# A change to a kernel

A Trainium2 kernel in Tile. Each change is traced through the code before it is run; then its result is given, and at the end why.

## The inputs

From the reference program:

~~~python
kernel_name = 'mk_seq_preln_d1_jaxref_r4_1d669d'
~~~

The reference program's inputs, by name, type and shape:

~~~text
L0_attn_x: float32 [8, 1024, 256]
L0_attn_ln_g: float32 [256]
L0_attn_ln_b: float32 [256]
L0_attn_W_in: float32 [256, 1024]
L0_attn_conv_w: float32 [512, 1, 4]
L0_attn_conv_b: float32 [512]
L0_attn_W_xproj: float32 [512, 96]
L0_attn_W_dt: float32 [64, 512]
L0_attn_b_dt: float32 [512]
L0_attn_A_log: float32 [512, 16]
L0_attn_D_param: float32 [512]
L0_attn_W_out: float32 [512, 256]
L0_ffn_Wg: float32 [256, 8]
L0_ffn_bg: float32 [8]
L0_ffn_W1: float32 [8, 256, 512]
L0_ffn_b1: float32 [8, 512]
L0_ffn_W2: float32 [8, 512, 256]
L0_ffn_b2: float32 [8, 256]
L0_ffn_gamma: float32 [256]
L0_ffn_beta: float32 [256]
~~~

## The kernel

This version passes the check below. Lines that stand in the diff are not repeated here, as marked.

~~~python
from contextlib import ExitStack
import concourse.bass as bass
import concourse.tile as tile
from concourse import mybir
# ... lines 5 to 10 stand in the diff
ALU = mybir.AluOpType
AX = mybir.AxisListType
PSUM = bass.MemoryType.PSUM
DRAM = bass.MemoryType.DRAM
B, L, DM = 8, 1024, 256
NTOK = B * L
DI = 512
NS = 16
DTR = 64
NE = 8
FF = 512
TC = 256
NCH = L // TC
NTT = NTOK // 128
EPS = 1e-5
MT = 256
NMT = (2 * NTOK + NE * (MT - 1)) // MT
RW = 260
WROW = 2308
NROW = NMT * MT
@with_exitstack
def tile_mamba_moe(
    ctx: ExitStack,
    tc: tile.TileContext,
    x, ln_g, ln_b, W_in, conv_w, conv_b, W_xproj, W_dt, b_dt, A_log, D_param, W_out,
    Wg, bg, b2, gamma, beta, wpack,
    c_ident, c_mask, c_su, c_dest, c_k33, c_desc, c_pcol, c_eidx,
    out,
):
    nc = tc.nc
    ve, se, ge, pe = nc.vector, nc.scalar, nc.gpsimd, nc.tensor
    dram = ctx.enter_context(tc.tile_pool(name="dram", bufs=1, space=DRAM))
    x1_d = dram.tile([NTOK, DM], F32, name="x1_d")
    xb_d = dram.tile([NTOK, DM], F32, name="xb_d")
    c_d = dram.tile([NS, NTOK], F32, name="c_d")
    xs_d = dram.tile([NROW, RW], F32, name="xs_d")
    o_d = dram.tile([2 * NTOK, DM], F32, name="o_d")
    keep = ctx.enter_context(tc.tile_pool(name="keep", bufs=1))
    ident = keep.tile([128, 128], F32, name="ident")
    nc.sync.dma_start(ident, c_ident)
    su = keep.tile([128, 128], F32, name="su")
    nc.sync.dma_start(su, c_su)
    ones = keep.tile([128, 128], F32, name="ones")
    ge.memset(ones, 1.0)
    mhalf = keep.tile([128, 16], F32, name="mhalf")
    ge.memset(mhalf, -0.5)
    rc = keep.tile([128, NE], F32, name="rc")
    ve.memset(rc, 0.0)
    desc = keep.tile([128, NE], F32, name="desc")
    nc.sync.dma_start(desc, c_desc)
    dest = keep.tile([128, 2, NTT], I32, name="dest")
    nc.sync.dma_start(dest, c_dest)
    eidx = keep.tile([128, NE], F32, name="eidx")
    nc.sync.dma_start(eidx, c_eidx)
    pcol = keep.tile([128, 1], F32, name="pcol")
    nc.sync.dma_start(pcol, c_pcol)
    k33 = keep.tile([128, 33], F32, name="k33")
    nc.sync.dma_start(k33, c_k33)
    alloc = keep.tile([128, NE], F32, name="alloc")
    ve.memset(alloc, 0.0)
    p0 = keep.tile([128, NE], F32, name="p0")
    ve.memset(p0, 0.0)
    tot = keep.tile([128, 1], F32, name="tot")
    ve.memset(tot, 0.0)
    pex = keep.tile([128, 1], F32, name="pex")
    ve.memset(pex, 0.0)
    def rstd(dst, var, tmp, n):
        ve.tensor_scalar(tmp, var, EPS, None, ALU.add)
        ge.tensor_tensor(dst, tmp, mhalf[:, :n], ALU.pow)
    with ExitStack() as p1:
        cst = p1.enter_context(tc.tile_pool(name="cst", bufs=1))
# ... lines 82 to 99 stand in the diff
            ve.tensor_tensor(wil, wi, wih.bitcast(F32), ALU.subtract)
            wd = ld.tile([128, DI], F32, name="wd")
            nc.sync.dma_start(wd[0:64], W_dt)
            nc.sync.dma_start(wd[64:128], W_dt)
            ve.tensor_copy(wdh, wd)
            ve.tensor_tensor(wdl, wd, wdh.bitcast(F32), ALU.subtract)
        wx = cst.tile([128, 4, 96], F32, name="wx")
        nc.sync.dma_start(wx, W_xproj.rearrange("(k p) f -> p k f", p=128))
        wo = cst.tile([128, 4, DM], F32, name="wo")
        nc.sync.dma_start(wo, W_out.rearrange("(k p) f -> p k f", p=128))
        wg = cst.tile([128, 2, NE], F32, name="wg")
        nc.sync.dma_start(wg, Wg.rearrange("(k p) f -> p k f", p=128))
        bgs = cst.tile([128, NE], F32, name="bgs")
        nc.sync.dma_start(bgs, bg.partition_broadcast(128))
        cw = cst.tile([128, 4, 4], F32, name="cw")
        nc.sync.dma_start(cw, conv_w.rearrange("(k p) o f -> p k (o f)", p=128))
        cb = cst.tile([128, 4], F32, name="cb")
        nc.sync.dma_start(cb, conv_b.rearrange("(k p) -> p k", p=128))
        bdt = cst.tile([128, 4], F32, name="bdt")
        nc.sync.dma_start(bdt, b_dt.rearrange("(k p) -> p k", p=128))
        dp = cst.tile([128, 4], F32, name="dp")
        nc.sync.dma_start(dp, D_param.rearrange("(k p) -> p k", p=128))
        lg = cst.tile([128, 2], F32, name="lg")
        nc.sync.dma_start(lg, ln_g.rearrange("(k p) -> p k", p=128))
        lb = cst.tile([128, 2], F32, name="lb")
# ... lines 125 to 134 stand in the diff
        nc.sync.dma_start(
            xs_d.rearrange("(r p) c -> p r c", p=128),
            patt.unsqueeze(1).broadcast_to([128, NROW // 128, RW]),
# ... lines 138 to 187 stand in the diff
                    ch = (pr * 2 + j) * 128
                    n = 0
                    for k in range(2):
# ... lines 191 to 301 stand in the diff
            f = F.pop(c)
            g = sb1.tile([128, 4, TC], F32, name="g")
            for d in range(4):
                ve.scalar_tensor_tensor(g[:, d, :], f["u"][:, d, :], dp[:, d : d + 1], f["ys"][d // 2][:, d % 2, :], ALU.mult, ALU.add)
            ve.tensor_tensor(g, g, f["sz"], ALU.mult)
            yield
            po = psm.tile([128, 2, DM], F32, name="pm")
# ... lines 309 to 314 stand in the diff
            bn = sb2.tile([128, 2, 6], F32, name="bn2")
# ... lines 316 to 324 stand in the diff
            nc.sync.dma_start(xb_d[T0 : T0 + TC, :].rearrange("(i p) d -> p i d", p=128), xb)
            yield
            tp = psm.tile([128, 2, TC], F32, name="pm")
# ... lines 328 to 333 stand in the diff
            pl = psm.tile([128, 2, NE], F32, name="pm")
# ... lines 335 to 340 stand in the diff
            yield
            if q == NCH - 1:
                yield from route(b)
        def route(b):
            lgt = LG.pop(b)
            S8 = [128, 8, NE]
            O = sb1.tile([128, 2, 8, NE], F32, name="O")
            lw = sb1.tile(S8, F32, name="lw")
            t8 = sb1.tile(S8, F32, name="t8")
            mx = sb1.tile([128, 4, 8], F32, name="mx")
            db = desc.unsqueeze(1).broadcast_to(S8)
            cur = lgt
            for k in range(2):
                ve.tensor_reduce(mx[:, k, :], cur, AX.X, ALU.max)
                ve.tensor_tensor(t8, cur, mx[:, k, :].unsqueeze(2).broadcast_to(S8), ALU.is_equal)
                ve.tensor_tensor(t8, t8, db, ALU.mult)
                ve.tensor_reduce(mx[:, 2, :], t8, AX.X, ALU.max)
                ve.tensor_tensor(O[:, k], t8, mx[:, 2, :].unsqueeze(2).broadcast_to(S8), ALU.is_equal)
                if k == 0:
                    ve.tensor_scalar(t8, O[:, 0], -1.0, 1.0, ALU.mult, ALU.add)
                    ve.tensor_tensor(lw, lgt, t8, ALU.mult)
                    ve.scalar_tensor_tensor(lw, O[:, 0], -3.0e38, lw, ALU.mult, ALU.add)
                    cur = lw
            gt = sb1.tile([128, 3, 8], F32, name="gt")
            ve.tensor_tensor(gt[:, 2, :], mx[:, 1, :], mx[:, 0, :], ALU.subtract)
            se.activation(gt[:, 2, :], gt[:, 2, :], AF.Exp)
            ve.tensor_scalar(gt[:, 1, :], gt[:, 2, :], 1.0, None, ALU.add)
            ve.reciprocal(gt[:, 0, :], gt[:, 1, :])
            ve.tensor_tensor(gt[:, 1, :], gt[:, 0, :], gt[:, 2, :], ALU.mult)
            yield
            ve.tensor_tensor(t8, O[:, 0], O[:, 1], ALU.add)
            pp = psm.tile([128, 2, 8, NE], F32, name="pm")
            t8f = t8.rearrange("p i e -> p (i e)")
            pe.matmul(pp[:, 0].rearrange("p i e -> p (i e)"), su, t8f, start=True, stop=True)
            pe.matmul(pp[:, 1].rearrange("p i e -> p (i e)"), ones, t8f, start=True, stop=True)
            cs = sb1.tile([128, NE, 8], F32, name="cs")
            for e in range(NE):
                ve.tensor_tensor_scan(cs[:, e, :], ones[:, 0:8], pp[:, 1, :, e], rc[:, e : e + 1], ALU.mult, ALU.add)
            csv = cs.rearrange("p e i -> p i e")
            ve.tensor_tensor(lw, csv, pp[:, 1], ALU.subtract)
            ve.tensor_tensor(lw, lw, pp[:, 0], ALU.add)
            ve.tensor_copy(rc, cs[:, :, 7])
            yield
            pk = sb1.tile([128, NE, 33], F32, name="pk")
            v = sb1.tile([128, 8, NE], F32, name="v")
            S33 = [128, NE, 33]
            ve.tensor_tensor(pk, rc.unsqueeze(2).broadcast_to(S33), k33.unsqueeze(1).broadcast_to(S33), ALU.is_gt)
            ve.tensor_reduce(v[:, 0, :], pk, AX.X, ALU.add)
            ve.tensor_tensor(v[:, 1, :], v[:, 0, :], alloc, ALU.subtract)
            ve.tensor_tensor_scan(v[:, 2, :], ones[:, 0:NE], v[:, 1, :], tot, ALU.mult, ALU.add)
            ve.tensor_tensor(v[:, 3, :], v[:, 2, :], v[:, 1, :], ALU.subtract)
            ve.tensor_tensor(v[:, 4, :], v[:, 3, :], alloc, ALU.subtract)
            ve.tensor_scalar(v[:, 4, :], v[:, 4, :], float(MT), None, ALU.mult)
            ve.tensor_scalar(v[:, 5, :], alloc, float(MT), None, ALU.mult)
            ve.tensor_tensor(v[:, 6, :], v[:, 4, :], p0, ALU.subtract)
            O2 = sb1.tile(S8, F32, name="O2")
            ve.tensor_tensor(O2, lw, v[:, 5, :].unsqueeze(1).broadcast_to(S8), ALU.is_ge)
            ve.tensor_tensor(O2, O2, v[:, 6, :].unsqueeze(1).broadcast_to(S8), ALU.mult)
            ve.tensor_tensor(O2, O2, p0.unsqueeze(1).broadcast_to(S8), ALU.add)
            ve.tensor_tensor(lw, lw, O2, ALU.add)
            ve.tensor_scalar(v[:, 7, :], v[:, 1, :], 0.0, None, ALU.is_gt)
            ve.tensor_tensor(v[:, 7, :], v[:, 7, :], v[:, 6, :], ALU.mult)
            ve.tensor_tensor(p0, p0, v[:, 7, :], ALU.add)
            ve.tensor_copy(alloc, v[:, 0, :])
            ve.tensor_copy(tot, v[:, 2, NE - 1 : NE])
            ve.tensor_scalar(v[:, 5, :], v[:, 3, :], pcol, None, ALU.is_le)
            ve.tensor_scalar(v[:, 6, :], v[:, 2, :], pcol, None, ALU.is_gt)
            ve.tensor_tensor(v[:, 5, :], v[:, 5, :], v[:, 6, :], ALU.mult)
            ve.tensor_tensor(v[:, 5, :], v[:, 5, :], eidx, ALU.mult)
            ve.tensor_reduce(v[:, 6, 0:1], v[:, 5, :], AX.X, ALU.add)
            ve.tensor_tensor(pex, pex, v[:, 6, 0:1], ALU.add)
            pos = sb1.tile([128, 2, 8], F32, name="pos")
            for k in range(2):
                ve.tensor_tensor(t8, O[:, k], lw, ALU.mult)
                ve.tensor_reduce(pos[:, k, :], t8, AX.X, ALU.add)
            posi = sb2.tile([128, 2, 8], I32, name="posi")
            ve.tensor_copy(posi, pos)
            yield
            for i in range(8):
                row = sb2.tile([128, 2, RW], F32, name="row")
                r0 = b * L + i * 128
                for k in range(2):
                    nc.sync.dma_start(row[:, k, 0:DM], xb_d[r0 : r0 + 128, :])
                ve.memset(row[:, :, 258:260], 0.0)
                ve.tensor_copy(row[:, :, 256:257].bitcast(I32), dest[:, :, b * 8 + i : b * 8 + i + 1])
                ve.tensor_copy(row[:, :, 257:258], gt[:, 0:2, i : i + 1])
                for k in range(2):
                    ge.indirect_dma_start(
                        xs_d, bass.IndirectOffsetOnAxis(ap=posi[:, k, i : i + 1].bitcast(U32), axis=0),
                        row[:, k, :], None,
                    )
# ... lines 432 to 460 stand in the diff
        m3 = p2.enter_context(tc.tile_pool(name="m3", bufs=3))
        q1 = p2.enter_context(tc.tile_pool(name="q1", bufs=2, space=PSUM))
        gam = m1.tile([128, DM], F32, name="gam")
        nc.sync.dma_start(gam, gamma.partition_broadcast(128))
        bet = m1.tile([128, DM], F32, name="bet")
        nc.sync.dma_start(bet, beta.partition_broadcast(128))
        dg = m1.tile([128, 128], F32, name="dg")
        ve.tensor_scalar(dg, ident, pex, None, ALU.mult)
        pw = q1.tile([128, 128], F32, name="pt")
        pe.matmul(pw, ones, dg, start=True, stop=True)
        wf = m1.tile([128, 128], F32, name="wf")
        ve.tensor_scalar(wf, pw, 128.0, pcol, ALU.mult, ALU.add)
        widx = m1.tile([128, 128], I32, name="widx")
        ve.tensor_copy(widx, wf)
        for j in range(NMT):
            wpk = m2.tile([128, WROW], F32, name="wpk")
            ge.indirect_dma_start(wpk, None, wpack, bass.IndirectOffsetOnAxis(ap=widx[:, j : j + 1].bitcast(U32), axis=0))
            xs2 = m3.tile([128, 2, RW], F32, name="xs2")
            nc.sync.dma_start(xs2, xs_d[j * MT : (j + 1) * MT, :].rearrange("(h p) c -> p h c", p=128))
            whi = m2.tile([128, 2048], F32R, name="whi")
            wlo = m2.tile([128, 2048], F32R, name="wlo")
            se.copy(whi, wpk[:, 0:2048])
            ve.tensor_tensor(wlo, wpk[:, 0:2048], whi.bitcast(F32), ALU.subtract)
            pt = q1.tile([128, 2, MT], F32, name="pt")
            for h in range(2):
                for k in range(2):
                    pe.transpose(pt[:, k, h * 128 : (h + 1) * 128], xs2[:, h, k * 128 : (k + 1) * 128], ident)
            xh = m2.tile([128, 2, MT], F32R, name="xh")
            xl = m2.tile([128, 2, MT], F32R, name="xl")
            se.copy(xh, pt)
            ve.tensor_tensor(xl, pt, xh.bitcast(F32), ALU.subtract)
            hf = m2.tile([128, 4, MT], F32, name="hf")
            for f2 in range(2):
                ph = q1.tile([128, 2, MT], F32, name="ph")
                for jj in range(2):
                    fo = (f2 * 2 + jj) * 128
                    n = 0
                    for k in range(2):
                        for w_, x_ in ((wlo, xh), (whi, xl), (whi, xh)):
                            pe.matmul(ph[:, jj, :], w_[:, k * 512 + fo : k * 512 + fo + 128], x_[:, k, :], start=(n == 0), stop=(n == 5))
                            n += 1
                    se.activation(hf[:, f2 * 2 + jj, :], ph[:, jj, :], AF.Relu, bias=wpk[:, 2048 + f2 * 2 + jj : 2049 + f2 * 2 + jj])
            hhi = m2.tile([128, 4, MT], F32R, name="hhi")
            hlo = m2.tile([128, 4, MT], F32R, name="hlo")
            ve.tensor_copy(hhi, hf)
            ve.tensor_tensor(hlo, hf, hhi.bitcast(F32), ALU.subtract)
            po = q1.tile([128, 2, DM], F32, name="po")
            ob = m3.tile([128, 2, DM], F32, name="ob")
            for h in range(2):
                n = 0
                for k in range(4):
                    for h_, w_ in ((hlo, whi), (hhi, wlo), (hhi, whi)):
                        pe.matmul(po[:, h, :], h_[:, k, h * 128 : (h + 1) * 128], w_[:, 1024 + k * 256 : 1280 + k * 256], start=(n == 0), stop=(n == 11))
                        n += 1
                ve.tensor_tensor(ob[:, h, :], po[:, h, :], wpk[:, 2052:2308], ALU.add)
                ge.tensor_scalar(ob[:, h, :], ob[:, h, :], xs2[:, h, 257:258], None, ALU.mult)
                ge.indirect_dma_start(
                    o_d, bass.IndirectOffsetOnAxis(ap=xs2[:, h, 256:257].bitcast(U32), axis=0),
                    ob[:, h, :], None, bounds_check=2 * NTOK - 1, oob_is_err=False,
                )
        for i in range(NTT // 2):
            r = slice(i * 256, i * 256 + 256)
            r2 = slice(NTOK + i * 256, NTOK + i * 256 + 256)
            ld = [m2.tile([128, 2, DM], F32, name=f"ld{k}") for k in range(4)]
            for t, s_ in zip(ld, (o_d[r, :], o_d[r2, :], xb_d[r, :], x1_d[r, :])):
                nc.sync.dma_start(t, s_.rearrange("(i p) d -> p i d", p=128))
            y = m2.tile([128, 2, DM], F32, name="y")
            ve.tensor_tensor(y, ld[0], ld[1], ALU.add)
            ve.tensor_tensor(y, y, ld[2], ALU.add)
            bn = m2.tile([128, 2, 6], F32, name="bn3")
            mv = m2.tile([128, 2, 2], F32, name="mv3")
            for h in range(2):
                ve.bn_stats(bn[:, h, :], y[:, h, :])
                ve.bn_aggr(mv[:, h, :], bn[:, h, :])
            sc = m2.tile([128, 2, 2], F32, name="sc3")
            rstd(sc[:, 0, :], mv[:, :, 1], sc[:, 1, :], 2)
            for h in range(2):
                ve.tensor_scalar(y[:, h, :], y[:, h, :], mv[:, h, 0:1], sc[:, 0, h : h + 1], ALU.subtract, ALU.mult)
            S2 = [128, 2, DM]
            ge.tensor_tensor(y, y, gam.unsqueeze(1).broadcast_to(S2), ALU.mult)
            ge.tensor_tensor(ld[3], ld[3], bet.unsqueeze(1).broadcast_to(S2), ALU.add)
            ve.tensor_tensor(y, y, ld[3], ALU.add)
            nc.sync.dma_start(out.rearrange("b l d -> (b l) d")[r, :].rearrange("(i p) d -> p i d", p=128), y)
_NAMES = {
    "x": "L0_attn_x", "ln_g": "L0_attn_ln_g", "ln_b": "L0_attn_ln_b", "W_in": "L0_attn_W_in",
    "conv_w": "L0_attn_conv_w", "conv_b": "L0_attn_conv_b", "W_xproj": "L0_attn_W_xproj",
    "W_dt": "L0_attn_W_dt", "b_dt": "L0_attn_b_dt", "A_log": "L0_attn_A_log",
    "D_param": "L0_attn_D_param", "W_out": "L0_attn_W_out", "Wg": "L0_ffn_Wg", "bg": "L0_ffn_bg",
    "b2": "L0_ffn_b2", "gamma": "L0_ffn_gamma", "beta": "L0_ffn_beta",
}
def kernel(**inputs):
    import numpy as np
    import concourse.bacc as bacc
    from concourse.bass_utils import run_bass_kernel_spmd
    arrs = {k: np.ascontiguousarray(inputs[v]) for k, v in _NAMES.items()}
    W1 = np.asarray(inputs["L0_ffn_W1"]).reshape(NE, 2, 128, FF).transpose(0, 2, 1, 3).reshape(NE, 128, 1024)
    W2 = np.asarray(inputs["L0_ffn_W2"]).reshape(NE, 4, 128, DM).transpose(0, 2, 1, 3).reshape(NE, 128, 1024)
    b1 = np.asarray(inputs["L0_ffn_b1"]).reshape(NE, 4, 128).transpose(0, 2, 1)
    b2r = np.broadcast_to(np.asarray(inputs["L0_ffn_b2"])[:, None, :], (NE, 128, DM))
    arrs["wpack"] = np.ascontiguousarray(np.concatenate([W1, W2, b1, b2r], axis=2).reshape(NE * 128, WROW))
# ... lines 561 to 567 stand in the diff
    arrs["c_k33"] = np.broadcast_to(np.arange(33, dtype=f) * MT, (128, 33)).copy()
    arrs["c_desc"] = np.broadcast_to(NE - np.arange(NE, dtype=f), (128, NE)).copy()
    arrs["c_pcol"] = p[:, None].astype(f)
    arrs["c_eidx"] = np.broadcast_to(np.arange(NE, dtype=f), (128, NE)).copy()
    nc = bacc.Bacc("TRN2", target_bir_lowering=False, num_devices=1)
    feed, args = {}, {}
    for k, a in arrs.items():
        feed["in_" + k] = a
        args[k] = nc.dram_tensor("in_" + k, a.shape, mybir.dt.from_np(a.dtype), kind="ExternalInput").ap()
    args["out"] = nc.dram_tensor("out_0_dram", (B, L, DM), F32, kind="ExternalOutput").ap()
    with tile.TileContext(nc) as tc:
        tile_mamba_moe(tc, **args)
    r = run_bass_kernel_spmd(nc, [feed], core_ids=[0])
    return r.results[0]["out_0_dram"]
~~~

## The check

Each version is built for the chip and then run in the instruction-level simulator with its race detector on. The run must end, and the outputs must be finite and agree with the reference within bounds. A version can fail by a data race, a semaphore race, a deadlock, NaN or inf, wrong values, a read of memory that it has not written, or a refusal by the build. The simulator fills memory that was never written with NaN and refuses most reads of bytes that still belong to an earlier tile. Tile gives a tile its slot at its first write; tiles of one tag take their slots in the order in which the code first writes them, while other ready work may be reordered; a deadlock over slots is found when the kernel is built.

## Change 1, to the kernel above

~~~diff
--- before.py
+++ after.py
@@ -5,6 +5,7 @@
 from concourse._compat import with_exitstack
 F32 = mybir.dt.float32
 F32R = mybir.dt.float32r
+BF16 = mybir.dt.bfloat16
 I32 = mybir.dt.int32
 U32 = mybir.dt.uint32
 AF = mybir.ActivationFunctionType
@@ -82,18 +83,21 @@
         sb1 = p1.enter_context(tc.tile_pool(name="sb1", bufs=1))
         sb2 = p1.enter_context(tc.tile_pool(name="sb2", bufs=2))
         sb3 = p1.enter_context(tc.tile_pool(name="sb3", bufs=3))
+        wdp = p1.enter_context(tc.tile_pool(name="wdp", bufs=3, space=DRAM))
         psb = p1.enter_context(tc.tile_pool(name="psb", bufs=2, space=PSUM))
         psy = p1.enter_context(tc.tile_pool(name="psy", bufs=1, space=PSUM))
         psm = p1.enter_context(tc.tile_pool(name="psm", bufs=2, space=PSUM))
-        identr = cst.tile([128, 128], F32R, name="identr")
-        ve.tensor_copy(identr, ident)
-        mask = cst.tile([128, 32], F32, name="mask")
-        nc.sync.dma_start(mask, c_mask)
+        identb = cst.tile([128, 128], BF16, name="identb")
+        ve.tensor_copy(identb, ident)
+        mask = cst.tile([128, 16, 4], BF16, name="mask")
         wih = cst.tile([128, 2, 2 * DI], F32R, name="wih")
         wil = cst.tile([128, 2, 2 * DI], F32R, name="wil")
         wdh = cst.tile([128, DI], F32R, name="wdh")
         wdl = cst.tile([128, DI], F32R, name="wdl")
         with tc.tile_pool(name="ld", bufs=1) as ld:
+            mf = ld.tile([128, 16], F32, name="mf")
+            nc.sync.dma_start(mf, c_mask)
+            ve.tensor_copy(mask, mf.unsqueeze(2).broadcast_to([128, 16, 4]))
             wi = ld.tile([128, 2, 2 * DI], F32, name="wi")
             nc.sync.dma_start(wi, W_in.rearrange("(k p) f -> p k f", p=128))
             ve.tensor_copy(wih, wi)
@@ -125,10 +129,10 @@
         nc.sync.dma_start(lb, ln_b.rearrange("(k p) -> p k", p=128))
         Aneg = cst.tile([128, 4, NS], F32, name="Aneg")
         nc.sync.dma_start(Aneg, A_log.rearrange("(k p) f -> p k f", p=128))
-        se.preload_act_table_set("natural_log_exp_and_others")
         se.activation(Aneg, Aneg, AF.Exp)
         ve.tensor_scalar(Aneg, Aneg, -1.0, None, ALU.mult)
         st = cst.tile([128, 4, NS], F32, name="st")
+        xin = cst.tile([128, 4, TC + 3], F32, name="xin")
         patt = cst.tile([128, RW], F32, name="patt")
         ve.memset(patt, 0.0)
         ve.memset(patt[:, 256:257].bitcast(I32), 2 * NTOK)
@@ -138,50 +142,55 @@
         )
         F = {}
         LG = {}
-        prev_xin = [None]
         def front(c):
             b, q = divmod(c, NCH)
             T0 = c * TC
             xt = sb2.tile([128, 2, DM], F32, name="xt")
             nc.sync.dma_start(xt, x[b, q * TC : (q + 1) * TC, :].rearrange("(i p) d -> p i d", p=128))
+            yield
             bn = sb2.tile([128, 2, 6], F32, name="bn")
             mv = sb2.tile([128, 2, 2], F32, name="mv")
             for i in range(2):
                 ve.bn_stats(bn[:, i, :], xt[:, i, :])
+            for i in range(2):
                 ve.bn_aggr(mv[:, i, :], bn[:, i, :])
             sc = sb2.tile([128, 6, 2], F32, name="sc")
             rstd(sc[:, 0, :], mv[:, :, 1], sc[:, 1, :], 2)
+            yield
             ve.tensor_tensor(sc[:, 1, :], sc[:, 0, :], sc[:, 0, :], ALU.mult)
             ve.tensor_tensor(sc[:, 1, :], sc[:, 1, :], mv[:, :, 1], ALU.mult)
-            rstd(sc[:, 2, :], sc[:, 1, :], sc[:, 3, :], 2)
-            ve.tensor_tensor(sc[:, 2, :], sc[:, 2, :], sc[:, 0, :], ALU.mult)
             ve.tensor_scalar(sc[:, 4, :], sc[:, 0, :], 1.0, None, ALU.add)
             ve.tensor_tensor(sc[:, 5, :], sc[:, 0, :], mv[:, :, 0], ALU.mult)
-            hn = sb1.tile([128, 2, DM], F32, name="hn")
+            rstd(sc[:, 2, :], sc[:, 1, :], sc[:, 3, :], 2)
             xs = sb3.tile([128, 2, DM], F32, name="xs")
             for i in range(2):
-                ve.tensor_scalar(hn[:, i, :], xt[:, i, :], mv[:, i, 0:1], sc[:, 2, i : i + 1], ALU.subtract, ALU.mult)
                 ve.tensor_scalar(xs[:, i, :], xt[:, i, :], sc[:, 4, i : i + 1], sc[:, 5, i : i + 1], ALU.mult, ALU.subtract)
             yield
+            ve.tensor_tensor(sc[:, 2, :], sc[:, 2, :], sc[:, 0, :], ALU.mult)
+            for i in range(2):
+                ve.tensor_scalar(xt[:, i, :], xt[:, i, :], mv[:, i, 0:1], sc[:, 2, i : i + 1], ALU.subtract, ALU.mult)
+            yield
             tp = psm.tile([128, 2, TC], F32, name="pm")
             for i in range(2):
                 for k in range(2):
-                    pe.transpose(tp[:, k, i * 128 : (i + 1) * 128], hn[:, i, k * 128 : (k + 1) * 128], ident)
+                    pe.transpose(tp[:, k, i * 128 : (i + 1) * 128], xt[:, i, k * 128 : (k + 1) * 128], ident)
+            yield
             hT = sb1.tile([128, 2, TC], F32, name="hT")
             for k in range(2):
                 se.activation(hT[:, k, :], tp[:, k, :], AF.Identity, scale=lg[:, k : k + 1], bias=lb[:, k : k + 1])
             hh = sb1.tile([128, 2, TC], F32R, name="hh")
             hl = sb1.tile([128, 2, TC], F32R, name="hl")
+            yield
             ve.tensor_copy(hh, hT)
             ve.tensor_tensor(hl, hT, hh.bitcast(F32), ALU.subtract)
-            yield
-            xin = sb2.tile([128, 4, TC + 3], F32, name="xin")
-            sz = sb2.tile([128, 4, TC], F32, name="sz")
             if q == 0:
                 ve.memset(xin[:, :, 0:3], 0.0)
             else:
-                ve.tensor_copy(xin[:, :, 0:3], prev_xin[0][:, :, TC : TC + 3])
-            prev_xin[0] = xin
+                ve.tensor_copy(xin[:, :, 0:3], xin[:, :, TC : TC + 3])
+            yield
+            usz = sb2.tile([128, 8, TC], F32, name="usz")
+            u = usz[:, 0:4, :]
+            pend = []
             for pr in range(4):
                 pm = psm.tile([128, 2, TC], F32, name="pm")
                 for j in range(2):
@@ -191,111 +200,151 @@
                         for w_, h_ in ((wil, hh), (wih, hl), (wih, hh)):
                             pe.matmul(pm[:, j, :], w_[:, k, ch : ch + 128], h_[:, k, :], start=(n == 0), stop=(n == 5))
                             n += 1
+                yield
                 if pr < 2:
                     se.copy(xin[:, 2 * pr : 2 * pr + 2, 3:], pm)
                 else:
-                    se.activation(sz[:, 2 * pr - 4 : 2 * pr - 2, :], pm, AF.Silu)
-                yield
-            u = sb2.tile([128, 4, TC], F32, name="u")
-            for d in range(4):
-                ve.tensor_scalar(u[:, d, :], xin[:, d, 0:TC], cw[:, d, 0:1], cb[:, d : d + 1], ALU.mult, ALU.add)
-                for t in range(1, 4):
-                    ve.scalar_tensor_tensor(u[:, d, :], xin[:, d, t : t + TC], cw[:, d, t : t + 1], u[:, d, :], ALU.mult, ALU.add)
-                yield
-            se.activation(u, u, AF.Silu)
+                    se.copy(usz[:, 2 * pr : 2 * pr + 2, :], pm)
+                if pr >= 1:
+                    for d in (2 * pr - 2, 2 * pr - 1) if pr < 3 else ():
+                        ve.tensor_scalar(u[:, d, :], xin[:, d, 0:TC], cw[:, d, 0:1], cb[:, d : d + 1], ALU.mult, ALU.add)
+                        for t in range(1, 4):
+                            ve.scalar_tensor_tensor(u[:, d, :], xin[:, d, t : t + TC], cw[:, d, t : t + 1], u[:, d, :], ALU.mult, ALU.add)
+            yield
+            se.activation(usz, usz, AF.Silu)
             se.preload_act_table_set("natural_log_exp_and_others")
             yield
             px = psm.tile([128, 2 * TC], F32, name="pm")
             for k in range(4):
                 pe.matmul(px[0:96, 0:TC], wx[:, k, :], u[:, k, :], start=(k == 0), stop=(k == 3))
+            yield
             dts = sb1.tile([128, TC], F32R, name="dts")
             se.copy(dts[0:64], px[0:64, 0:TC])
-            ve.tensor_tensor(dts[64:128], px[0:64, 0:TC], dts[0:64].bitcast(F32), ALU.subtract)
             bc = sb1.tile([128, TC], F32, name="bc")
             se.copy(bc[64:96], px[64:96, 0:TC])
             nc.sync.dma_start(c_d[:, T0 : T0 + TC], bc[80:96])
-            bhl = sb1.tile([128, 8, 2, 2, 32], F32R, name="bhl")
-            bs = bc[64:80].rearrange("p (b t) -> p b t", t=32)
-            for p in range(2):
-                ve.tensor_copy(bhl[64:80, :, p, 0, :], bs)
-                ve.tensor_tensor(bhl[64:80, :, p, 1, :], bs, bhl[64:80, :, p, 0, :].bitcast(F32), ALU.subtract)
+            ve.tensor_tensor(dts[64:128], px[0:64, 0:TC], dts[0:64].bitcast(F32), ALU.subtract)
             yield
             delta = sb2.tile([128, 4, TC], F32, name="delta")
+            w = sb1.tile([128, 4, TC], F32, name="w")
             for pr in range(2):
                 pm = psm.tile([128, 2, TC], F32, name="pm")
                 for j in range(2):
                     d = pr * 2 + j
                     pe.matmul(pm[:, j, :], wdl[:, d * 128 : (d + 1) * 128], dts, start=True, stop=False)
                     pe.matmul(pm[:, j, :], wdh[:, d * 128 : (d + 1) * 128], dts, start=False, stop=True)
+                yield
+                for j in range(2):
+                    d = pr * 2 + j
                     se.activation(delta[:, d, :], pm[:, j, :], AF.Identity, bias=bdt[:, d : d + 1])
-            w = sb1.tile([128, 4, TC], F32, name="w")
+            yield
             ve.tensor_scalar(w, delta, 40.0, None, ALU.min)
+            bhl = sb1.tile([128, 16, 8, 16], BF16, name="bhl")
+            bq = bc[64:80].rearrange("p (k t) -> p k t", t=16)
+            br = sb1.tile([128, 16, 16], F32, name="br")
+            b3 = [16, 16, 3, 16]
+            ve.tensor_copy(bhl[64:80, :, 0:7:3, :], bq.unsqueeze(2).broadcast_to(b3))
+            ve.tensor_tensor(br[64:80], bq, bhl[64:80, :, 0, :], ALU.subtract)
+            ve.tensor_copy(bhl[64:80, :, 1:8:3, :], br[64:80].unsqueeze(2).broadcast_to(b3))
+            b2_ = [16, 16, 2, 16]
+            ve.tensor_tensor(
+                bhl[64:80, :, 2:6:3, :], br[64:80].unsqueeze(2).broadcast_to(b2_), bhl[64:80, :, 1:2, :].broadcast_to(b2_), ALU.subtract
+            )
+            yield
             se.activation(w, w, AF.Exp)
             se.activation(w, w, AF.Ln, bias=1.0)
+            pb = psm.tile([128, 16, NS], F32, name="pm")
+            for tb in range(16):
+                pe.matmul(pb[:, tb, :], bhl[64:80, tb].rearrange("p c t -> p (c t)"), identb[64:80, 64:80], start=True, stop=True)
+            b4 = sb2.tile([128, 16, NS], BF16, name="b4")
+            yield
             ve.tensor_tensor(delta, delta, w, ALU.max)
-            yield
-            ve.tensor_tensor(w, delta, u, ALU.mult)
-            wt = sb1.tile([128, 2, 2, DI], F32R, name="wt")
+            ge.tensor_tensor(w, delta, u, ALU.mult)
+            se.copy(b4, pb)
+            yield
+            wt = sb1.tile([128, 3, 2, DI], BF16, name="wt")
+            wr = sb1.tile([128, DI], F32, name="wr")
+            w_d = wdp.tile([3, TC, DI], BF16, name="w_d")
             for i in range(2):
                 pm = psm.tile([128, DI], F32, name="pm")
                 for d in range(4):
                     pe.transpose(pm[:, d * 128 : (d + 1) * 128], w[:, d, i * 128 : (i + 1) * 128], ident)
+                yield
                 se.copy(wt[:, 0, i, :], pm)
-                ve.tensor_tensor(wt[:, 1, i, :], pm, wt[:, 0, i, :].bitcast(F32), ALU.subtract)
-            w4 = sb2.tile([128, 4, 2, DI], F32R, name="w4")
-            for p in range(2):
-                for q2 in range(2):
-                    r0 = (2 * p + q2) * 32
-                    for j in range(4):
-                        nc.sync.dma_start(w4[r0 : r0 + 32, j].bitcast(F32), wt[32 * j : 32 * j + 32, p].bitcast(F32))
-            pb = psm.tile([128, 8, NS], F32, name="pm")
-            for tb in range(8):
-                pe.matmul(pb[:, tb, :], bhl[64:80, tb].rearrange("p a b t -> p (a b t)"), identr[64:80, 64:80], start=True, stop=True)
-            b4 = sb2.tile([128, 8, NS], F32, name="b4")
-            se.copy(b4, pb)
-            F[c] = dict(u=u, sz=sz, delta=delta, w4=w4, b4=b4, xs=xs)
-            yield
-        def scan_pieces(c):
-            b, q = divmod(c, NCH)
+                ve.tensor_tensor(wr, pm, wt[:, 0, i, :], ALU.subtract)
+                yield
+                se.copy(wt[:, 1, i, :], wr)
+                ve.tensor_tensor(wt[:, 2, i, :], wr, wt[:, 1, i, :], ALU.subtract)
+                for p in range(3):
+                    nc.sync.dma_start(w_d[p, i * 128 : (i + 1) * 128, :], wt[:, p, i, :])
+            yield
+            w4 = sb2.tile([128, 16, DI], BF16, name="w4")
+            for cc in range(8):
+                nc.sync.dma_start(w4[16 * cc : 16 * cc + 16], w_d[cc // 3].rearrange("(k t) d -> t k d", t=16))
+            F[c] = dict(u=u, sz=usz[:, 4:8, :], delta=delta, w4=w4, b4=b4, xs=xs)
+            yield
+        P = {}
+        def pc(i):
+            c, r = divmod(i, 16)
+            return c, r // 4, r % 4
+        def stA(i):
+            c, nq, d = pc(i)
+            a = sb3.tile([128, 4, TC], F32, name="a")
+            for k in range(4):
+                n = nq * 4 + k
+                se.activation(a[:, k, :], F[c]["delta"][:, d, :], AF.Exp, scale=Aneg[:, d, n : n + 1])
+            P[i] = dict(a=a)
+        def stR(i):
+            c, nq, d = pc(i)
             T0 = c * TC
+            n0 = nq * 4
+            cbc = sb2.tile([128, 4, TC], F32, name="cbc")
+            nc.sync.dma_start(cbc, c_d[n0 : n0 + 4, T0 : T0 + TC].partition_broadcast(128))
+            R = sb2.tile([128, 16, 16, 4], BF16, name="R")
+            RS = [128, 16, 16, 4]
+            ve.tensor_tensor(
+                R, F[c]["b4"][:, :, n0 : n0 + 4].unsqueeze(2).broadcast_to(RS), mask.unsqueeze(1).broadcast_to(RS), ALU.mult
+            )
+            F[c]["R", nq] = R
+            F[c]["C", nq] = cbc
+        def stB(i):
+            c, nq, d = pc(i)
+            R = F[c]["R", nq]
+            w4 = F[c]["w4"]
+            pb = psb.tile([128, TC * 4], F32, name="pb")
+            for tb in range(16):
+                pe.matmul(
+                    pb[:, tb * 64 : (tb + 1) * 64],
+                    w4[:, tb, d * 128 : (d + 1) * 128],
+                    R[:, tb].rearrange("p t n -> p (t n)"),
+                    start=True, stop=True,
+                )
+            P[i]["pb"] = pb
+        def stS(i):
+            c, nq, d = pc(i)
+            q = c % NCH
+            n0 = nq * 4
+            f = P[i]
+            s = sb3.tile([128, 4, TC], F32, name="s")
+            for k in range(4):
+                init = 0.0 if q == 0 else st[:, d, n0 + k : n0 + k + 1]
+                ve.tensor_tensor_scan(s[:, k, :], f["a"][:, k, :], f["pb"][:, k : TC * 4 : 4], init, ALU.mult, ALU.add)
+            if q < NCH - 1:
+                ve.tensor_copy(st[:, d, n0 : n0 + 4], s[:, :, TC - 1])
+            p = sb3.tile([128, 4, TC], F32, name="p")
+            ge.tensor_tensor(p, s, F[c]["C", nq], ALU.mult)
+            f["p"] = p
+        def stY(i):
+            c, nq, d = pc(i)
             f = F[c]
-            ys = [psy.tile([128, 2, TC], F32, name=f"py{h}") for h in range(2)]
-            f["ys"] = ys
-            for nq in range(4):
-                n0 = nq * 4
-                cbc = sb2.tile([128, 4, TC], F32, name="cbc")
-                nc.sync.dma_start(cbc, c_d[n0 : n0 + 4, T0 : T0 + TC].partition_broadcast(128))
-                R = sb2.tile([128, 8, 32, 4], F32R, name="R")
-                ve.tensor_tensor(
-                    R,
-                    f["b4"][:, :, n0 : n0 + 4].unsqueeze(2).broadcast_to([128, 8, 32, 4]),
-                    mask.unsqueeze(1).unsqueeze(3).broadcast_to([128, 8, 32, 4]),
-                    ALU.mult,
+            if nq == 0 and d == 0:
+                f["ys"] = [psy.tile([128, 2, TC], F32, name=f"py{h}") for h in range(2)]
+            p = P.pop(i)["p"]
+            for k in range(4):
+                pe.matmul(
+                    f["ys"][d // 2][:, d % 2, :], ident, p[:, k, :],
+                    start=(nq == 0 and k == 0 and d % 2 == 0), stop=(nq == 3 and k == 3 and d % 2 == 1),
                 )
-                for d in range(4):
-                    a = sb2.tile([128, 4, TC], F32, name="a")
-                    for k in range(4):
-                        se.activation(a[:, k, :], f["delta"][:, d, :], AF.Exp, scale=Aneg[:, d, n0 + k : n0 + k + 1])
-                    pb = psb.tile([128, TC * 4], F32, name="pb")
-                    for tb in range(8):
-                        i, j = divmod(tb, 4)
-                        pe.matmul(
-                            pb[:, tb * 128 : (tb + 1) * 128],
-                            f["w4"][:, j, i, d * 128 : (d + 1) * 128],
-                            R[:, tb].rearrange("p t n -> p (t n)"),
-                            start=True, stop=True,
-                        )
-                    s = sb2.tile([128, 4, TC], F32, name="s")
-                    for k in range(4):
-                        init = 0.0 if q == 0 else st[:, d, n0 + k : n0 + k + 1]
-                        ve.tensor_tensor_scan(s[:, k, :], a[:, k, :], pb[:, k : TC * 4 : 4], init, ALU.mult, ALU.add)
-                    if q < NCH - 1:
-                        ve.tensor_copy(st[:, d, n0 : n0 + 4], s[:, :, TC - 1])
-                    p = sb2.tile([128, 4, TC], F32, name="p")
-                    ge.tensor_tensor(p, s, cbc, ALU.mult)
-                    for k in range(4):
-                        pe.matmul(ys[d // 2][:, d % 2, :], ident, p[:, k, :], start=(nq == 0 and k == 0 and d % 2 == 0), stop=(nq == 3 and k == 3 and d % 2 == 1))
-                    yield
         def post(c):
             b, q = divmod(c, NCH)
             T0 = c * TC
@@ -309,6 +358,8 @@
             for i in range(2):
                 for d in range(4):
                     pe.matmul(po[:, i, :], g[:, d, i * 128 : (i + 1) * 128], wo[:, d, :], start=(d == 0), stop=(d == 3))
+            yield
+            yield
             x1 = sb2.tile([128, 2, DM], F32, name="x1")
             ve.tensor_tensor(x1, po, f["xs"], ALU.add)
             nc.sync.dma_start(x1_d[T0 : T0 + TC, :].rearrange("(i p) d -> p i d", p=128), x1)
@@ -316,9 +367,11 @@
             mv = sb2.tile([128, 2, 2], F32, name="mv2")
             for i in range(2):
                 ve.bn_stats(bn[:, i, :], x1[:, i, :])
+            for i in range(2):
                 ve.bn_aggr(mv[:, i, :], bn[:, i, :])
             sc = sb2.tile([128, 2, 2], F32, name="sc2")
             rstd(sc[:, 0, :], mv[:, :, 1], sc[:, 1, :], 2)
+            yield
             xb = sb2.tile([128, 2, DM], F32, name="xb")
             for i in range(2):
                 ve.tensor_scalar(xb[:, i, :], x1[:, i, :], mv[:, i, 0:1], sc[:, 0, i : i + 1], ALU.subtract, ALU.mult)
@@ -328,6 +381,7 @@
             for i in range(2):
                 for k in range(2):
                     pe.transpose(tp[:, k, i * 128 : (i + 1) * 128], xb[:, i, k * 128 : (k + 1) * 128], ident)
+            yield
             xbT = sb1.tile([128, 2, TC], F32, name="xbT")
             se.copy(xbT, tp)
             yield
@@ -335,6 +389,8 @@
             for i in range(2):
                 for k in range(2):
                     pe.matmul(pl[:, i, :], xbT[:, k, i * 128 : (i + 1) * 128], wg[:, k, :], start=(k == 0), stop=(k == 1))
+            yield
+            yield
             if q == 0:
                 LG[b] = sb2.tile([128, 8, NE], F32, name="lgt")
             ve.tensor_tensor(LG[b][:, 2 * q : 2 * q + 2, :], pl, bgs.unsqueeze(1).broadcast_to([128, 2, NE]), ALU.add)
@@ -432,29 +488,35 @@
                 if i % 2:
                     yield
         NC_ = B * NCH
-        for _ in front(0):
-            pass
-        bg_work = []
-        def pump(n):
-            for _ in range(n):
-                while bg_work:
-                    try:
-                        next(bg_work[0])
-                        break
-                    except StopIteration:
-                        bg_work.pop(0)
-                if not bg_work:
-                    return
-        for c in range(NC_):
-            if c + 1 < NC_:
-                bg_work.append(front(c + 1))
-            for _ in scan_pieces(c):
-                pump(2)
-            while bg_work:
-                pump(1)
-            bg_work.append(post(c))
-        while bg_work:
-            pump(1)
+        NP = NC_ * 16
+        active = []
+        def pump():
+            for g_ in list(active):
+                if next(g_, "end") == "end":
+                    active.remove(g_)
+        with tc.manual_schedule():
+            for g_ in (front(0),):
+                for _ in g_:
+                    pass
+            LEAD = 30
+            for i in range(-2 - LEAD + 16, NP + 3):
+                if (i + LEAD) % 16 == 0 and 1 <= (i + LEAD) // 16 < NC_:
+                    active.append(front((i + LEAD) // 16))
+                if 0 <= i + 2 < NP:
+                    stA(i + 2)
+                if 0 <= i + 1 < NP:
+                    if (i + 1) % 4 == 0:
+                        stR(i + 1)
+                    stB(i + 1)
+                if 0 <= i < NP:
+                    stS(i)
+                if 0 <= i - 2 < NP:
+                    stY(i - 2)
+                    if (i - 2) % 16 == 15:
+                        active.append(post((i - 2) // 16))
+                pump()
+            while active:
+                pump()
     with ExitStack() as p2:
         m1 = p2.enter_context(tc.tile_pool(name="m1", bufs=1))
         m2 = p2.enter_context(tc.tile_pool(name="m2", bufs=2))
@@ -561,7 +623,7 @@
     f = np.float32
     p = np.arange(128)
     arrs["c_ident"] = np.eye(128, dtype=f)
-    arrs["c_mask"] = (p[:, None] % 32 == np.arange(32)[None, :]).astype(f)
+    arrs["c_mask"] = (p[:, None] % 16 == np.arange(16)[None, :]).astype(f)
     arrs["c_su"] = (p[:, None] < p[None, :]).astype(f)
     tok = np.arange(NTT)[None, :] * 128 + p[:, None]
     arrs["c_dest"] = np.stack([tok, tok + NTOK], axis=1).astype(np.int32)
~~~

### Trace

1. Hunks in order.
 - Constants: `BF16`; `identb` and `mask` [128,16,4] in bf16; `wdp` DRAM pool, 3 bufs; `xin` now one persistent `cst` tile.
 - `front`: more yields, `xt` scaled in place, and `usz` [128,8,TC] (sb2) in place of `u` and `sz`. `bhl`, `wt`, `w4` become three-part bf16 splits, with `w4` loaded through DRAM `w_d`.
 - `scan_pieces` becomes `stA/stR/stB/stS/stY`; `a`, `s`, `p` move to sb3.
 - `post`: extra yields round `po`, `tp`, `pl`.
 - Driver: `tc.manual_schedule()`, `LEAD = 30`, one `pump()` per piece.
 - `c_mask` is now modulo 16, width 16.

2. Are the new operands legal? `pb` takes `bhl` and `identb`, both bf16, on partitions 64:80, K=16, M = 8*16 = 128. The main product takes `w4` and `R`, both bf16, N = 64 per block. 16 blocks of 64 fp32 fill 4 KiB, and block 7 ends exactly at 2 KiB, so none crosses a bank. `mask` is written by `ve.tensor_copy(mask, mf...)` from a 16-column load, and `c_mask` has 16 columns. These operands close.

3. Do the split products match? Row group cc of `w4` gets part cc // 3: 0,0,0,1,1,1,2,2. `bhl` slots 0,3,6 hold the high part, 1,4,7 the middle, 2,5 the low. The pairs are hh, hm, hl, mh, mm, ml, lh, lm, with only low times low missing. Row p = 16*cc + t is selected by `p % 16 == t`. `rearrange("(k t) d -> t k d", t=16)` puts token 16k+t on row t. The numbers are right.

4. PSUM space: psb 2 x 4 KiB = 4 banks, psy 2, psm 2. All 8 are used, so it fits. The `py` flags keep `start` only on the first product of each bank.

5. SBUF space, bytes per partition with 32-byte padding: keep about 2528, cst 32544, sb1 34880, sb2 2 x 44160 = 88320, sb3 3 x 14336 = 43008. The sum is 201280. The `ld` pool on top adds 8192 + 2048 + 64, giving 211584 against about 208 KiB. It fits by about 1,200 bytes.

6. Is `F[c]` ready for the scan? The yields of `front` are: 1 after the `xt` load, 2 rstd, 3 `xs`, 4 scaling, 5 transposes, 6 `hT`, 7 `xin` head, 8 to 11 the `pr` loop, 12 after it, 13 Silu, 14 `px`, 15 `dts`, 16 and 17 delta products, 18, 19 `bhl`, 20 `pb`, 21 `b4`, 22 to 25 transposes and splits, 26, 27 `w4`. `front(c)` starts at i = 16c-30, so step k runs at i = 16c-31+k. Step 27 lands at 16c-4, and `stA(16c)` runs at 16c-2. Every name exists in time. The last trip's `while active` drains the posts.

7. Do the stage tiles rotate within their slots in written order?
 - `a`: at i, `stA(i+2)` precedes `stS(i)`, so i, i+1, i+2 are live, three slots of three.
 - psb: `stB(i+1)` precedes `stS(i)`, two of two.
 - `p`: `stS(i)` precedes `stY(i-2)`, three of three.
 - `cbc`: two of two; `R`: one of two.
 - `py` (one slot): its last read is in `post(c)` step 1 at i = 16c+17. The next write is `stY(16c+16)` at i = 16c+18, so it closes.
 - `xs`: the write for c+3 is at 16c+20 and the read in `post(c)` step 4 is also at 16c+20. `post(c)` stands earlier in `active`, so it closes.

8. `xin` is now shared by all chunks. `front(c+1)` first writes it in step 7 at i = 16c-8; `front(c)` last reads it in step 11 at i = 16c-20. No overlap, and the carry `xin[:, :, TC:TC+3]` is still chunk c's.

9. Does `usz` rotate within two slots? Its first write is `ve.tensor_scalar(u[:, d, :], ...)` for pr = 1, reached after yield 9, so in step 10: i = 16c-21. Its last reads are in `post(c)` step 1: `ve.scalar_tensor_tensor(g[:, d, :], f["u"]...)` and `ve.tensor_tensor(g, g, f["sz"], ...)`, at i = 16c+17. By hand:
 - usz(0) is written in `front(0)`, run whole before the loop.
 - usz(1) is written at i = -5.
 - usz(2) is written at i = 11, step 10 of `front(2)`, which began at i = 2.
 - usz(0) is read by `post(0)`, appended at i = 17.
 At i = 11 both slots belong to usz(0) and usz(1), and neither has had its last read.

10. Could the wait resolve on its own? The blocked instruction is on VectorE, and the readers that free usz(0) are VectorE instructions written later. VectorE's queue is strict FIFO, as the Trainium skill's PSUM page states. The write waits for a release that only instructions behind it can give. Also, those reads need `ys` of chunk 0, whose last scans, `stS(12)` to `stS(15)`, are VectorE work at i = 12 to 15, again behind the blocked write. The block is `tc.manual_schedule()`, so the written order is taken as the issue order. The cycle holds on VectorE alone, in any timing. The old code had `u` and `sz` in two slots too, but started `front(c+1)` only beside the scan of c.

11. psm, two slots, at i = 23: `post(0)` step 6 (i = 22) wrote its `tp` and `front(3)` step 5 (i = 22) wrote its own. `front(2)` step 22 then wants a third `pm`, ahead of both readers. Their ACT readers could still run if only per-engine order is fixed, so this place is uncertain. It lies later than step 9.

12. `delta` for comparison: written in step 17 at 16c-14, last used by `stA(16c+15)` at 16c+13, rewritten for c+2 at 16c+18. It closes. `w4` is rewritten at 16c+28 and closes too.

13. Weighing: operands, arithmetic, space and the stage rotation hold. The lead of 30 pieces makes three `usz` tiles live where sb2 gives two, and the third write stands before the freeing reads on the same queue. That is certain under the written order and met at i = 11; the psm shortage at i = 23 is second. The forecast is a slot deadlock found at build. What remains uncertain is how strictly the manual block keeps the written order.

Verdict before the run: it deadlocks (chance of passing: 10 in 100).

### Result

The version deadlocked.

~~~text
DeadlockException: Deadlock detected!
Tile usz_972 (needed by I-1080, InstTensorScalarPtr from kernel.py::210) is waiting for a slot of tag 'usz' (without tag= or offset=, a tile's tag is its name) of pool 'sb2' (bufs=2); all of that tag's slots are held by usz_207, usz_411.
Tile pb_1171 (needed by I-1172, InstMatmult from kernel.py::316) is waiting for a slot of tag 'pb' (without tag= or offset=, a tile's tag is its name) of pool 'psb' (bufs=2); all of that tag's slots are held by pb_1045, pb_1106.
If the tiles on a line above must be live at the same time, raise bufs= for their tag or give some of them another tag.
  line 640, in kernel: with tile.TileContext(nc) as tc:
~~~

## Trying a fix

Step 9 found this: `usz_207` and `usz_411` fill the two `sb2` slots while I-1080 needs one for `usz_972`; `pb_1171` (I-1172) waits behind it. Steps 4, 5 and 11 rule out more slots, so `front` must start later and step faster, at most one at once.

~~~diff
--- before.py
+++ after.py
@@ -499,8 +499,8 @@
                 for _ in g_:
                     pass
-            LEAD = 30
+            LEAD = 17
             for i in range(-2 - LEAD + 16, NP + 3):
                 if (i + LEAD) % 16 == 0 and 1 <= (i + LEAD) // 16 < NC_:
-                    active.append(front((i + LEAD) // 16))
+                    active.extend([front((i + LEAD) // 16)] * 2)
                 if 0 <= i + 2 < NP:
                     stA(i + 2)
~~~

Listed twice, `front(c)` takes two steps a trip: step 10 at 16c-13, after `post(c-2)` reads at 16c-15, and step 27 at 16c-4, before `stA(16c)` at 16c-2. It ends within 14 trips, so one front and one post hold at most two `pm` tiles. Space is unchanged. The risk is a hidden second fault, such as a race or a refused bf16 operand; the slot counts close. Chance of passing: 82 in 100.

The patched version passed the check.

The run confirms that two slots suffice once `front` starts at 16c-17 with two steps a trip; it was not run on a chip. The patch cures the fault for the check, giving up the lead of 30 and two overlapping fronts. "Steps 4, 5 and 11 rule out more slots" is too strong for step 5, which rules out a third `usz` slot only with the pools opened as they are: without `ld` that slot makes 209472, under about 208 KiB, so `sb3` with the working pools opened after `ld` would be another place for `usz`. That would leave step 11's doubt about `pm` open.

## Why change 1 failed

The rule, from the check's text and the message, is that a tile takes its slot at its first write and keeps it until its last access, so no freeing read may be held behind the write that reuses the slot, neither by the order of its own engine nor by what it needs first.

Before the change the driver gave that order: `post(c-1)` entered `bg_work` ahead of `front(c+1)`, `pump` finished the first entry before the next, and the list was drained after each scan.

On a chip. The build stops while the instructions are being ordered, so no program exists and nothing reaches a chip.

The trace in hindsight. The forecast was right, by the real cause. Step 9 decided it with i = 11 against i = 17, and step 10 closed the cycle on VectorE. The recounts of the 27 yields and the space sum of 211584 agree. Step 10 rested on a guess, that `tc.manual_schedule()` keeps the written order; the message bears it out for VectorE. It does not show one order over all engines: `pb_1106`, written at i = 12 after the blocked write of i = 11, already held its slot. The second suspicion, step 11's three `pm` tiles at i = 23, is not settled by the two runs shown: the first run stopped earlier, and in the patched version only one front is active at a time, so that three-way shortage does not arise.

To carry over. When a software pipeline's lead is lengthened under a manual schedule, compute for each tag the trip of its first write and the trip of its last read, and count the tiles live between them against `bufs`. Where they exceed it, see whether a freeing access stands behind the new first write on the same queue or waits for it through other work; if so, shorten the span or add a slot; when a slot is added, add up the bytes again together with every pool open at that time.
